# A change to a kernel

A Trainium2 kernel in raw Bass. Each change is traced through the code before it is run; then its result is given, and at the end why.

## The inputs

From the reference program:

~~~python
kernel_name = 'mk_recurrent_d2_jaxref_r8_4292d5'
~~~

The reference program's inputs, by name, type and shape:

~~~text
L0_attn_q: float32 [8, 512, 128]
L0_attn_W_query: float32 [16, 128, 8]
L0_attn_W_key: float32 [16, 128, 8]
L0_attn_W_val: float32 [16, 128, 8]
L0_attn_W_out: float32 [16, 8, 128]
L0_ffn_norm_w: float32 [128]
L0_ffn_w_macro: float32 [4, 128]
L0_ffn_w_micro: float32 [4, 2, 128]
L0_ffn_w1: float32 [8, 256, 128]
L0_ffn_w2: float32 [8, 128, 256]
L1_attn_random_phases: float32 [128]
L1_attn_W_mag: float32 [128, 128]
L1_attn_b_mag: float32 [128]
L1_attn_W_q: float32 [128, 128]
L1_attn_b_q: float32 [128]
L1_attn_ln_g: float32 [512]
L1_attn_ln_b: float32 [512]
L1_attn_W1: float32 [256, 512]
L1_attn_b1: float32 [256]
L1_attn_W2: float32 [128, 256]
L1_attn_b2: float32 [128]
L1_ffn_router_w: float32 [8, 128]
L1_ffn_w1: float32 [128, 1024]
L1_ffn_w2: float32 [1024, 128]
~~~

## The kernel

This version passes the check below. Parts that the changes do not touch are left out, as marked.

~~~python
from contextlib import ExitStack
import numpy as np
import concourse.bass as bass
from concourse import mybir
F32 = mybir.dt.float32
F32R = mybir.dt.float32r
BF16 = mybir.dt.bfloat16
ALU = mybir.AluOpType
ACT = mybir.ActivationFunctionType
AX = mybir.AxisListType
P = 128
B, S, D = 8, 512, 128
NT = S // P
H, HD = 16, 8
HJ = H // 2
PIECES = 3
Q_PART = (0, 0, 0, 1, 1, 2)
K_PART = (0, 1, 2, 0, 1, 0)
ROWS = len(Q_PART) * HD
STACK_Q = ((0, 0, 0, 3), (3 * HD, 1, 0, 2), (5 * HD, 2, 0, 1))
STACK_K = ((0, 0, 1, 3), (3 * HD, 0, 1, 2), (5 * HD, 0, 0, 1))
STACK_DMAS = 2 * (len(STACK_Q) + len(STACK_K)) + 2
E0, F0 = 8, 256
C0 = E0 * F0 // P
LOOPS = 2
GROUPS = 4
E1 = 8
G1 = 2 * D
CTX = 4
ROUND = float(1.5 * 2 ** 23)
TWO_PI_A = 6.28125
TWO_PI_B = float(2 * np.pi - 6.28125)
PI_BELOW = 3.1415925
MAG = 2.5
FIRST = dict(ident=128, wq=128, wk=128, wv=128, wr=GROUPS + E0, norm_w=1, phases=1, b_mag=1, b_q=1,
             ln_g=CTX, ln_b=CTX, lower=128, pos=S)
SECOND = dict(wo=128, w_mag=128, w_q=128, w2m=G1, wr1=E1, w1m=CTX * G1)
def columns(widths, name):
    at = 0
    for n, w in widths.items():
        if n == name:
            return slice(at, at + w)
        at += w
def build(nc, x, first, second, w1, w2, v1, v2, rows, out):
    ctx = ExitStack()
    with ctx:
        def sb(name, shape, dt=F32):
            return ctx.enter_context(nc.sbuf_tensor(name, shape, dt))
        def psum(name, shape, dt=F32):
            return ctx.enter_context(nc.psum_tensor(name, shape, dt))
        c_first = sb("c_first", [P, sum(FIRST.values())])
        c_second = sb("c_second", [P, sum(SECOND.values())])
        def f_(name):
            return c_first[:, columns(FIRST, name)]
        def g_(name):
            return c_second[:, columns(SECOND, name)]
# ... lines 57 to 61 left out
        w1_hi, w1_lo = sb("w1_hi", [P, C0 * P], F32R), sb("w1_lo", [P, C0 * P], F32R)
# ... lines 63 to 125 left out
        scr = [nc.dram_tensor(f"scr_{n}", [PIECES, 2, HD * HJ, S], BF16).ap() for n in "qk"]
        scr_m = nc.dram_tensor("scr_m", [2, PIECES * HJ, S], BF16).ap()
        zeros = nc.dram_tensor("zeros", [PIECES, HJ, S], BF16).ap()
        ps_s = psum("ps_s", [P, 4, S])
        ps_u = psum("ps_u", [P, 2, S])
        ps_y = psum("ps_y", [P, S])
        ps_m = psum("ps_m", [P, S])
        ps_u16 = ps_u[:, 0, :].bitcast(BF16)
        y_bank = (ps_y, ps_m)
        def y2_bank(ex):
            return (ps_y[:, :], ps_m[:, :], ps_u[:, 0, :], ps_u[:, 1, :])[ex % 4 if ex < 7 else 0]
        def u_bank(loop, c):
            if loop == 0 and c < HEAD_CHUNKS:
                return ps_s[:, c, :]
            ring = (ps_u[:, 0, :], ps_u[:, 1, :], ps_y[:, :])
            return ring[c % 3] if c < 12 else ring[c % 2]
        def last_bank(t):
            return ps_m if t < NT // 2 else ps_u[:, 1, :]
        def sem(name):
            return ctx.enter_context(nc.semaphore(name))
        first_in, second_in, v_in = sem("first_in"), sem("second_in"), sem("v_in")
        w_in = sem("w_in")
        x_in, stored, zeroed = sem("x_in"), sem("stored"), sem("zeroed")
# ... lines 149 to 154 left out
        for name in (
            "nstats_ok nrstd_ok nz_ok nssq_ok nzs_ok nzT_ps nT_ok qkv_ps part_ok rest_ok parts_ok v_ok "
            "scr_out stack_in x_used ssq_ok rstd_ok zs_ok z_ok zT_ps xT_ok hi_ok lo_ok lg_ps lg_ok lt_in lt_ok "
            "cw_ok u_ps h_ok y_ps yc_ok za_ok zc_ok s1_ps max_ok mp_ok mpt_ps mpt_ok m_out early_shift late_shift s2_ps p_ok "
            "pv_ps o_ok oN_ps on_ok onT_ps hT_ok att_ps gate_ok x1_ok stats_ok yn_ok ynb_ok mq_ps r_ok b_ok abs_ok head_T_ps head_xT_ok head_hi_ok head_lo_ok head_lg_ps head_u_ps tg_ok ph_ok "
            "sc_ok acc_ok inv_in mem_ok f_ps a_ok sg_in sg_ok c01_ok rot_in ri_ok sq_ok g_ps var_ok ga_ok "
            "ge_ok gT_ps gT_ok mlp_ps share_ok out_ok dve pool"
        ).split():
            body[name] = sem(name)
        numbers = sorted(int(s.num) for s in body.values())
        assert numbers[-1] - numbers[0] == len(numbers) - 1
        w = type("W", (), body)
        shifted = (w.early_shift, w.late_shift)
        ACT_SHARES = 3
        HEAD_CHUNKS = 2
        POOL_SQUARES = range(0, 6)
        UNITS = 2 * H
        ROUND_UNITS = UNITS // 2
        ORDER = [half * HJ + 2 * g + a for g in range(4) for half in range(2) for a in range(2)]
        after = {}
        for n in range(UNITS):
            r_ = n % ROUND_UNITS
            if n < ROUND_UNITS:
                at = (0, (2, 4, 6, 8)[r_] if r_ < 4 else 9 + r_)
            else:
                at = (1, (-1, -1, 3, 6, 8)[r_] if r_ < 5 else 7 + r_)
            after.setdefault(at, []).append(n)
        block = ctx.enter_context(nc.Block())
        @block.sync
        def _(e):
            def stack(in_body):
                for which in range(2):
                    e.wait_ge(w.parts_ok, which + 1)
# ... lines 188 to 192 left out
                for which in range(2):
                    for half in range(2):
                        dst = k_st if which else q_st[:, half]
                        for pattern in (STACK_K if which else STACK_Q):
                            row, first_part, step, n = pattern
# ... lines 198 to 207 left out
            def shift(r):
                e.wait_ge(w.mpt_ok, r + 1)
                e.dma_start(scr_m[r], mpt[:, :]).then_inc(w.m_out, 16)
                e.wait_ge(w.m_out, 16 * (r + 1))
                src = scr_m[r].rearrange("(p g h a) n -> p g h a n", g=2, h=2, a=2)
                for half in range(2):
                    at = 64 * half + ROWS
                    for g in range(2):
                        e.dma_start(q_st[at:at + PIECES, half, 4 * r + 2 * g:4 * r + 2 * g + 2, :], src[:, g, half]
                                    ).then_inc(shifted[r], 16)
            def gather():
                e.wait_ge(met, 4)
                e.nop().then_inc(met, -4)
                e.sem_clear(range(numbers[0], numbers[-1] + 1))
                for n in go:
                    e.sem_inc(go[n], 1)
# ... lines 224 to 233 left out
            e.dma_start(w2_sb[:, :, :], w2.rearrange("p (c d) -> p c d", c=C0)).then_inc(v_in, 16)
            e.dma_start(v2_sb[:, :, :], v2.rearrange("p (c d) -> p c d", c=E1)).then_inc(v_in, 16)
            e.wait_ge(w.stack_in, 16 * STACK_DMAS)
            e.sem_inc(stored, 16)
# ... lines 238 to 251 left out
        def meet(e, name):
            e.drain().then_inc(met, 1)
            e.wait_ge(go[name], 1)
            e.nop().then_inc(go[name], -1)
        @block.tensor
        def _(e):
            def transposed(src, dst, idt, done):
                for t in range(NT):
                    i = e.transpose(dst(t), src(t), idt)
                i.then_inc(done, 1)
            def next_T(in_body):
                e.wait_ge(w.nz_ok, 1)
                if in_body:
                    e.wait_ge(w.p_ok, 2 * 4 * NT)
                transposed(lambda t: z[:, t, :], lambda t: ps_s[:, 3, t * P:(t + 1) * P], ident, w.nzT_ps)
            def next_q():
                e.wait_ge(w.nT_ok, 1)
                e.matmul(ps_s[:, 0, :], wq, nT[:, :], start=True, stop=True).then_inc(w.qkv_ps, 1)
            def next_k():
                e.matmul(ps_s[:, 1, :], wk, nT[:, :], start=True, stop=True).then_inc(w.qkv_ps, 1)
            def next_v():
                for t in range(NT):
                    i = e.matmul(ps_s[:, 2, t * P:(t + 1) * P], nT[:, t * P:(t + 1) * P], wv, start=True, stop=True)
                i.then_inc(w.qkv_ps, 1)
            def unit(n):
                if n >= 2:
                    e.wait_ge(w.max_ok, n - 1)
                elif n:
                    e.wait_ge(w.lg_ok, 1)
                else:
                    e.wait_ge(w.h_ok, HEAD_CHUNKS)
                half, j = ORDER[n // 2] // HJ, ORDER[n // 2] % HJ
                for a in range(2):
                    t = 2 * (n % 2) + a
                    i = e.matmul(ps_s[:, t, :], q_st[:, half, j, t * P:(t + 1) * P], k_st[:, j, :],
                                 start=True, stop=True)
                i.then_inc(w.s1_ps, 1)
            def shift_rows(r):
                e.wait_ge(w.mp_ok, r + 1)
                e.wait_ge(w.h_ok, C0 * (r + 1))
                transposed(lambda t: mp[:, t, :], lambda t: ps_u16[0:PIECES * HJ, t * P:(t + 1) * P],
                           ident_b[:, :], w.mpt_ps)
            def logits(bank, done):
                for t in range(NT):
                    i = e.matmul(bank[:, t * 12:(t + 1) * 12], xT[:, t * P:(t + 1) * P], wr, start=True, stop=True)
                i.then_inc(done, 1)
            def first_chunk(u, c, low_ready, done):
                cols = slice(c * P, (c + 1) * P)
                e.matmul(u, w1_hi[:, cols], x_hi[:, :], start=True, stop=False)
                e.matmul(u, w1_lo[:, cols], x_hi[:, :], start=False, stop=False)
                if low_ready is not None:
                    e.wait_ge(low_ready, 1)
                e.matmul(u, w1_hi[:, cols], x_lo[:, :], start=False, stop=True).then_inc(done, 1)
            def head_T():
                e.wait_ge(w.nzs_ok, 1)
                transposed(lambda t: zs[:, t, :], lambda t: ps_s[:, 3, t * P:(t + 1) * P], ident, w.head_T_ps)
            def head_logits():
                e.wait_ge(w.head_xT_ok, 1)
                logits(ps_s[:, 2, :], w.head_lg_ps)
            def head_chunks():
                e.wait_ge(w.head_hi_ok, 1)
                for c in range(HEAD_CHUNKS):
                    first_chunk(u_bank(0, c), c, w.head_lo_ok if c == 0 else None, w.head_u_ps)
            def second_product(bank, n, ex, t, weights, per):
                for c in range(per):
                    m = per * ex + c
                    i = e.matmul(bank[:, t * P:(t + 1) * P], hid[:, m, t * P:(t + 1) * P], weights[:, m, :],
                                 start=c == 0, stop=c == per - 1)
                if t == NT - 1 or (n < LOOPS and ex == E0 - 1 and t == NT // 2 - 1):
                    i.then_inc(w.y_ps, 1)
            e.wait_ge(first_in, 16)
            next_T(False)
# ... lines 324 to 333 left out
            for c in range(CTX):
                e.matmul(ps_m[:, 0:G1], hid[:, 8, c * P:(c + 1) * P], w1m[:, c, :], start=c == 0, stop=False)
            e.matmul(ps_m[:, 0:G1], ones[0:1, :], rows_sb[:, 0:G1], start=False, stop=True)
            i = e.matmul(ps_m[:, G1:G1 + D], ones[0:1, :], rows_sb[:, G1:G1 + D], start=True, stop=True)
            i.then_inc(set_act, 1)
            e.wait_ge(v_in, 32)
            meet(e, "pe")
            with e.Fori(0, B):
                for loop in range(LOOPS):
                    if loop:
                        for m in after[(1, -1)]:
                            unit(m)
                        for t in range(NT):
                            e.wait_ge(w.zs_ok, t + 1)
                            i = e.transpose(ps_m[:, t * P:(t + 1) * P], zs[:, t, :], ident)
                        i.then_inc(w.zT_ps, 1)
                        e.wait_ge(w.xT_ok, 1)
                        logits(ps_m, w.lg_ps)
                        e.wait_ge(w.hi_ok, 1)
                        e.wait_ge(w.mpt_ok, 1)
                    for i_ in range(0 if loop else HEAD_CHUNKS, C0):
                        n = C0 * loop + i_
                        if i_ >= 3:
                            e.wait_ge(w.h_ok, n - 2 if i_ < 14 else n - 1)
                        first_chunk(u_bank(loop, i_), i_, w.lo_ok if n == C0 else None, w.u_ps)
                        for m in after.get((loop, i_), ()):
                            unit(m)
                    for ex in range(E0):
                        e.wait_ge(w.h_ok, C0 * loop + 2 * ex + 2)
                        if ex == 1 and loop:
                            e.wait_ge(w.lg_ok, 2)
                        if ex >= 2:
                            e.wait_ge(w.yc_ok, (E0 - 2) * loop + ex - 1)
                        if ex == E0 - 1:
                            shift_rows(loop)
                        for t in range(NT):
                            bank = last_bank(t) if ex == E0 - 1 else y_bank[ex % 2]
                            second_product(bank, loop, ex, t, w2_sb, 2)
                            if t % 2:
                                for m in after.get((loop, C0 + 2 * ex + t // 2), ()):
                                    unit(m)
                def heads(g):
                    return [(0, 2 * g), (0, 2 * g + 1), (1, 2 * g), (1, 2 * g + 1)]
                def scores(v, pair):
                    g, kt = v // NT, v % NT
                    if v == 0:
                        e.wait_ge(w.max_ok, UNITS - 1 + pair)
                        e.wait_ge(w.early_shift, 64)
                    else:
                        e.wait_ge(w.p_ok, 2 * (v - 1) + pair + 1)
                    if g == 2 and kt == 0:
                        e.wait_ge(w.late_shift, 64)
                    for a in range(2):
                        half, j = heads(g)[2 * pair + a]
                        i = e.matmul(ps_s[:, 2 * pair + a, :], k_st[:, j, kt * P:(kt + 1) * P], q_st[:, half, j, :],
                                     start=True, stop=True)
                    i.then_inc(w.s2_ps, 1)
                def values(v):
                    g, kt = v // NT, v % NT
                    e.wait_ge(w.p_ok, 2 * v + 2)
                    if kt == 0:
                        if g >= 2:
                            e.wait_ge(w.o_ok, g - 1)
                        elif g == 1:
                            e.wait_ge(w.z_ok, 2 * NT * LOOPS)
                        else:
                            e.wait_ge(w.mpt_ok, 2)
                    for a, (half, j) in enumerate(heads(g)):
                        i = e.matmul(ps_u[32 * a:32 * a + 32, g % 2, :], v_aug[:, kt * H + HJ * half + j, :],
                                     probs[:, v % 2, a, :], start=kt == 0, stop=kt == NT - 1,
                                     tile_position=(0, 32 * a))
                    i.then_inc(w.pv_ps, 1)
                def back(g):
                    e.wait_ge(w.o_ok, g + 1)
                    if g:
                        e.wait_ge(w.on_ok, g)
                    else:
                        e.wait_ge(w.z_ok, 2 * NT * LOOPS)
                    transposed(lambda t: o_sb[:, t * P:(t + 1) * P], lambda t: ps_m[:, t * P:(t + 1) * P],
                               ident, w.oN_ps)
                scores(0, 0)
                scores(0, 1)
                for v in range(4 * NT):
                    if v + 1 < 4 * NT:
                        scores(v + 1, 0)
                        scores(v + 1, 1)
                    values(v)
                    if v % NT == 1 and v > NT:
                        back(v // NT - 1)
                next_T(True)
                back(3)
                next_q()
                e.wait_ge(w.on_ok, 4)
                transposed(lambda t: on[:, t, :, :].rearrange("p g k -> p (g k)"),
                           lambda t: ps_m[:, t * P:(t + 1) * P], ident, w.onT_ps)
                e.wait_ge(w.hT_ok, 1)
                for t in range(NT):
                    i = e.matmul(ps_y[:, t * P:(t + 1) * P], hT[:, t * P:(t + 1) * P], wo, start=True, stop=True)
                i.then_inc(w.att_ps, 1)
                next_k()
                next_v()
                for t in range(NT):
                    e.wait_ge(w.yn_ok, t + 1)
                    i = e.transpose(ps_m[:, t * P:(t + 1) * P], yn[:, t, :], ident)
                i.then_inc(w.zT_ps, 1)
                e.wait_ge(w.xT_ok, LOOPS)
                e.wait_ge(w.o_ok, 4)
                e.matmul(ps_u[:, 0, :], w_mag, xT[:, :], start=True, stop=True).then_inc(w.mq_ps, 1)
                for t in range(NT):
                    i = e.matmul(ps_m[:, t * E1:(t + 1) * E1], xT[:, t * P:(t + 1) * P], wr1,
                                 start=True, stop=True)
                i.then_inc(w.lg_ps, 1)
                e.matmul(ps_u[:, 1, :], w_q, xT[:, :], start=True, stop=True).then_inc(w.mq_ps, 1)
                e.wait_ge(w.hi_ok, LOOPS)
                e.wait_ge(w.rest_ok, 2)
                e.wait_ge(w.part_ok, 2)
                for i_ in range(E1):
                    if i_ == 2:
                        e.wait_ge(w.v_ok, 1)
                    if i_ >= 4:
                        e.wait_ge(w.r_ok, i_ - 3)
                    u, cols = ps_s[:, i_ % 4, :], slice(i_ * P, (i_ + 1) * P)
                    e.matmul(u, v1_hi[:, cols], x_hi[:, :], start=True, stop=False)
                    e.matmul(u, v1_lo[:, cols], x_hi[:, :], start=False, stop=False)
                    if i_ == 0:
                        e.wait_ge(w.lo_ok, LOOPS)
                    e.matmul(u, v1_hi[:, cols], x_lo[:, :], start=False, stop=True).then_inc(w.f_ps, 1)
                def second_of(ex):
                    if ex in POOL_SQUARES:
                        e.wait_ge(w.b_ok, ex + 1)
                    else:
                        e.wait_ge(w.a_ok, ex + 1 - len(POOL_SQUARES))
                    if ex < 4:
                        e.wait_ge((w.x1_ok, w.sg_in, w.tg_ok, w.ph_ok)[ex], 1)
                    elif ex < 7:
                        e.wait_ge(w.yc_ok, (E0 - 2) * LOOPS + ex - 3)
                    else:
                        e.wait_ge(w.share_ok, 2)
                    for t in range(NT):
                        second_product(y2_bank(ex), LOOPS, ex, t, v2_sb, 1)
                second_of(0)
                second_of(1)
                e.wait_ge(w.r_ok, E1)
                e.wait_ge(w.c01_ok, 2)
                for t in range(NT):
                    for c in range(2):
                        e.matmul(ps_s[:, t, 0:G1 + 1], ctxt[:, c, t * P:(t + 1) * P], w1g[:, c, :],
                                 start=c == 0, stop=False)
                second_of(2)
                second_of(3)
                e.wait_ge(w.sq_ok, 3)
                for t in range(NT):
# ... lines 486 to 489 left out
                for t in range(NT):
                    for c in range(2, CTX):
                        i = e.matmul(ps_s[:, t, 0:G1 + 1], ctxt[:, c, t * P:(t + 1) * P], w1g[:, c, :],
                                     start=False, stop=c == CTX - 1)
                i.then_inc(w.g_ps, 1)
                second_of(4)
                second_of(5)
                for t in range(NT):
                    e.wait_ge(w.ge_ok, t + 1)
                    if t == 0:
                        e.wait_ge(w.ga_ok, NT)
                    for c in range(2):
                        i = e.transpose(ps_s[:, c, t * P:(t + 1) * P], ga[:, t, c * P:(c + 1) * P], ident)
                i.then_inc(w.gT_ps, 1)
                head_T()
                second_of(6)
                head_logits()
                e.wait_ge(w.gT_ok, 1)
                e.wait_ge(w.share_ok, 1)
                for t in range(NT):
                    for c in range(2):
                        i = e.matmul(ps_u[:, 1, t * P:(t + 1) * P], gT[:, c, t * P:(t + 1) * P], w2m[:, c, :],
                                     start=c == 0, stop=c == 1)
                i.then_inc(w.mlp_ps, 1)
                second_of(7)
                head_chunks()
                meet(e, "pe")
        @block.scalar
        def _(e):
            a = e.activation
            def next_T():
                e.wait_ge(w.nzT_ps, 1)
                e.copy(nT[:, :], ps_s[:, 3, :]).then_inc(w.nT_ok, 1)
            def next_first():
                for which in range(2):
                    e.wait_ge(w.qkv_ps, which + 1)
                    e.copy(parts[:, which, 0, :], ps_s[:, which, :]).then_inc(w.part_ok, 1)
            def next_second():
                for which in range(2):
                    e.wait_ge(w.rest_ok, which + 1)
                    e.copy(parts[:, which, 1, :], rest[:, which, :]).then_inc(w.part_ok, 1)
            def head_xT():
                e.wait_ge(w.head_T_ps, 1)
                a(xT[:, :], ps_s[:, 3, :], ACT.Copy, scale=f_("norm_w")).then_inc(w.head_xT_ok, 1)
            def weighted(n, ex, dst, bank):
                e.wait_ge(w.y_ps, (E0 + 1) * n + ex + 1)
                for t in range(NT):
                    i = a(dst[:, t, :], bank[:, t * P:(t + 1) * P], ACT.Copy, scale=cw[:, t, ex:ex + 1])
                i.then_inc(w.yc_ok, 1)
            next_T()
            next_first()
# ... lines 541 to 549 left out
            with e.Fori(0, B):
                for loop in range(LOOPS):
                    if loop:
                        e.wait_ge(w.zT_ps, 1)
                        a(xT[:, :], ps_m[:, :], ACT.Copy, scale=f_("norm_w")).then_inc(w.xT_ok, 1)
                    for i in range(C0):
                        if i == 4:
                            e.wait_ge(w.lt_in, loop + 1)
                            a(lt[:, :, :], ld[:, :, :], ACT.Tanh, scale=0.5).then_inc(w.lt_ok, 1)
                        if loop or i >= HEAD_CHUNKS:
                            e.wait_ge(w.u_ps, C0 * loop + i + 1 - HEAD_CHUNKS)
                        a(hid[:, i, :], u_bank(loop, i), ACT.Silu).then_inc(w.h_ok, 1)
                    e.wait_ge(w.cw_ok, loop + 1)
                    for ex in range(E0 - 2):
                        n = (E0 - 2) * loop + ex
                        if n >= 2:
                            e.wait_ge(w.za_ok, n - 1)
                        weighted(loop, ex, part_y[:, n % 2], y_bank[ex % 2])
                    e.wait_ge(w.mpt_ps, loop + 1)
                    if loop:
                        e.wait_ge(w.m_out, 16)
                    e.copy(mpt[:, :], ps_u16[0:PIECES * HJ, 0:S]).then_inc(w.mpt_ok, 1)
                for v in range(4 * NT):
                    if v >= 2:
                        e.wait_ge(w.pv_ps, v - 1)
                    for pair in range(2):
                        e.wait_ge(w.s2_ps, 2 * v + pair + 1)
                        a(probs[:, v % 2, 2 * pair:2 * pair + 2, :], ps_s[:, 2 * pair:2 * pair + 2, :], ACT.Exp,
                          scale=float(HD) ** -0.5).then_inc(w.p_ok, 1)
                next_T()
# ... lines 580 to 583 left out
                next_first()
                e.wait_ge(w.zT_ps, LOOPS)
                e.copy(xT[:, :], ps_m[:, :]).then_inc(w.xT_ok, 1)
                next_second()
                e.wait_ge(w.mq_ps, 1)
                a(tg, ps_u[:, 0, :], ACT.Tanh, bias=b_mag_half[:, :], scale=0.5).then_inc(w.tg_ok, 1)
                def relu(i):
                    e.wait_ge(w.f_ps, i + 1)
                    a(hid[:, i, :], ps_s[:, i % 4, :], ACT.Relu).then_inc(w.r_ok, 1)
                e.wait_ge(w.acc_ok, 1)
                a(acc[:, :], acc[:, :], ACT.Sqrt, bias=tiny[:, :], scale=MAG).then_inc(w.inv_in, 1)
                for i in range(E1):
                    relu(i)
                e.wait_ge(w.ph_ok, 2)
                a(ph_abs, phq, ACT.Abs).then_inc(w.abs_ok, 1)
                a(sq, phq, ACT.Sin).then_inc(w.sc_ok, 1)
                e.wait_ge(w.abs_ok, 1)
                a(cq, ph_abs, ACT.Sin, bias=half_pi[:, :], scale=-1.0).then_inc(w.sc_ok, 1)
                a(squares[:, 2, :], xT[:, :], ACT.Square).then_inc(w.sq_ok, 1)
                for c in range(2):
                    e.wait_ge(w.mem_ok, c + 1)
                    a(squares[:, c, :], mem[:, c, :], ACT.Square).then_inc(w.sq_ok, 1)
                e.wait_ge(w.cw_ok, LOOPS + 1)
                e.wait_ge(w.x1_ok, 1)
                base = (E0 - 2) * LOOPS
                for ex in range(ACT_SHARES):
                    n = base + ex
                    if ex:
                        e.wait_ge(w.za_ok, base)
                    weighted(LOOPS, ex, part_y[:, n % 2] if ex else gate, y2_bank(ex))
                for t in range(NT):
                    e.wait_ge(w.ga_ok, t + 1)
                    a(ga[:, t, :], ga[:, t, :], ACT.Gelu).then_inc(w.ge_ok, 1)
                e.wait_ge(w.gT_ps, 1)
                e.copy(gT[:, :, :], ps_s[:, 0:2, :]).then_inc(w.gT_ok, 1)
                e.wait_ge(w.c01_ok, 2)
                head_xT()
                e.wait_ge(w.share_ok, E1 - ACT_SHARES)
                a(gate[:, :, :], gate[:, :, :], ACT.Silu).then_inc(w.gate_ok, 1)
                meet(e, "act")
        @block.gpsimd
        def _(e):
            count = [0]
            def link(ins):
                count[0] += 1
                ins.then_inc(w.pool, 1)
                e.wait_ge(w.pool, count[0])
            def power(dst, src, scale, eps, done):
                link(e.tensor_scalar(dst, src, scale, eps, ALU.mult, ALU.add))
                e.tensor_tensor(dst, dst, minus_half[:, :], ALU.pow).then_inc(done, 1)
            def next_norms():
                e.wait_ge(w.nstats_ok, 1)
                power(rstd_n[:, :], mv_n[:, :, 1], 1.0, 1e-5, w.nrstd_ok)
                e.wait_ge(w.nssq_ok, 1)
                power(rstd_n[:, :], ssq[:, :], 1.0 / D, 1e-6, w.nrstd_ok)
# ... lines 639 to 642 left out
            with e.Fori(0, B):
                count[0] = 0
                e.tensor_copy(xin[:, :, :], x_next[:, :, :]).then_inc(w.x_used, 1)
                def accumulate(n, ex, dst, last_in):
                    e.wait_ge(w.yc_ok, n + 1)
                    link_in = e.tensor_tensor(dst[:, :, :], dst[:, :, :], part_y[:, n % 2], ALU.add)
                    link_in.then_inc(w.za_ok, 1)
                for loop in range(LOOPS):
                    if loop:
                        e.wait_ge(w.ssq_ok, 1)
                        power(rstd[:, :], ssq[:, :], 1.0 / D, 1e-6, w.rstd_ok)
                        e.wait_ge(w.zs_ok, NT)
                    for ex in range(E0 - 2):
                        n = (E0 - 2) * loop + ex
                        if ex:
                            e.wait_ge(w.za_ok, n)
                        accumulate(n, ex, z, n)
                e.wait_ge(w.z_ok, 2 * NT * LOOPS)
                e.tensor_copy(gate[:, :, :], z[:, :, :]).then_inc(w.zc_ok, 1)
                next_norms()
                e.wait_ge(w.stats_ok, 1)
                power(rstd[:, :], mv[:, :, 1], 1.0, 1e-5, w.rstd_ok)
                e.wait_ge(w.xT_ok, LOOPS)
                e.tensor_tensor(ctxt[:, 0, :], xT[:, :], cos_phi[:, :], ALU.mult).then_inc(w.c01_ok, 1)
                e.wait_ge(w.sg_in, 1)
                e.tensor_tensor(le[:, :, 0:E1], euler[:, :].rearrange("p (t x) -> p t x", t=NT),
                                ld[:, :, 0:E1], ALU.pow).then_inc(w.sg_ok, 1)
                e.tensor_tensor(ctxt[:, 1, :], xT[:, :], sin_phi[:, :], ALU.mult).then_inc(w.c01_ok, 1)
                for i in POOL_SQUARES[:4]:
# ... lines 672 to 677 left out
                for which in range(2):
                    e.wait_ge(w.part_ok, which + 3)
                    e.tensor_tensor(parts[:, which, 2, :], rest[:, which, :], parts[:, which, 1, :], ALU.subtract
                                    ).then_inc(w.parts_ok, 1)
                e.tensor_tensor(yn[:, :, :], yn[:, :, :], b2_all[:, :].unsqueeze(1).to_broadcast([P, NT, D]), ALU.add
                                ).then_inc(w.ynb_ok, 1)
                for i in POOL_SQUARES[4:]:
                    e.wait_ge(w.r_ok, i + 1)
                    e.tensor_tensor(hid[:, i, :], hid[:, i, :], hid[:, i, :], ALU.mult).then_inc(w.b_ok, 1)
                base = (E0 - 2) * LOOPS
                for ex in range(1, ACT_SHARES):
                    n = base + ex
                    if ex == 2:
                        e.wait_ge(w.var_ok, 1)
                        power(rstd[:, :], var[:, :], 1.0, 1e-5, w.rstd_ok)
                    e.wait_ge(w.yc_ok, n + 1)
                    if ex > 1:
                        e.wait_ge(w.za_ok, n - 1)
                    e.tensor_tensor(gate[:, :, :], gate[:, :, :], part_y[:, n % 2], ALU.add).then_inc(w.za_ok, 1)
                meet(e, "pool")
        @block.vector
        def _(e):
            setup = [0]
            def step(ins):
                setup[0] += 1
                ins.then_inc(set_up, 1)
                e.wait_ge(set_up, setup[0])
            tt, ts, stt = e.tensor_tensor, e.tensor_scalar, e.scalar_tensor_tensor
            count = [0]
            def link(ins):
                count[0] += 1
                ins.then_inc(w.dve, 1)
                e.wait_ge(w.dve, count[0])
            def reduce_turns(chain, x_, t_):
                chain(ts(t_, x_, float(1 / (2 * np.pi)), ROUND, ALU.mult, ALU.add))
                chain(ts(t_, t_, ROUND, None, ALU.subtract))
                chain(stt(x_, t_, -TWO_PI_A, x_, ALU.mult, ALU.add))
                chain(stt(x_, t_, -TWO_PI_B, x_, ALU.mult, ALU.add))
            def norm_stats(src, bn, m, done):
                for t in range(NT):
                    i = e.bn_stats(bn[:, t, :], src[:, t, :])
                link(i)
                for t in range(NT):
                    i = e.bn_aggr(m[:, t, :], bn[:, t, :])
                i.then_inc(done, 1)
            def norm_apply(src, dst, m, r, done):
                for t in range(NT):
                    i = ts(dst[:, t, :], src[:, t, :], m[:, t, 0:1], r[:, t:t + 1], ALU.subtract, ALU.mult)
                i.then_inc(done, 1)
            def sum_squares(done):
                for t in range(NT):
                    i = e.tensor_tensor_reduce(zs[:, t, :], z[:, t, :], z[:, t, :], 1.0, 0.0, ALU.mult,
                                               ALU.add, ssq[:, t:t + 1])
                i.then_inc(done, 1)
            def rms_apply(r, done):
                for t in range(NT):
                    i = ts(zs[:, t, :], z[:, t, :], r[:, t:t + 1], None, ALU.mult)
                i.then_inc(done, 1)
            def next_norms():
                e.wait_ge(x_in, 16)
                e.nop().then_inc(x_in, -16)
                norm_stats(x_next, bn6_n, mv_n, w.nstats_ok)
                e.wait_ge(w.nrstd_ok, 1)
                norm_apply(x_next, z, mv_n, rstd_n, w.nz_ok)
                e.wait_ge(w.nz_ok, 1)
                sum_squares(w.nssq_ok)
                e.wait_ge(w.nrstd_ok, 2)
                rms_apply(rstd_n, w.nzs_ok)
            def split_x(n, ready, hi_ok, lo_ok):
                e.wait_ge(ready, n)
                e.tensor_copy(x_hi[:, :], xT[:, :]).then_inc(hi_ok, 1)
                e.wait_ge(hi_ok, n)
                tt(x_lo[:, :], xT[:, :], x_hi[:, :].bitcast(F32), ALU.subtract).then_inc(lo_ok, 1)
            def next_rest():
                for which in range(2):
                    e.wait_ge(w.part_ok, which + 1)
                    tt(rest[:, which, :], ps_s[:, which, :], parts[:, which, 0, :], ALU.subtract
                       ).then_inc(w.rest_ok, 1)
            def next_third():
                for which in range(2):
                    e.wait_ge(w.part_ok, which + 3)
                    tt(parts[:, which, 2, :], rest[:, which, :], parts[:, which, 1, :], ALU.subtract
                       ).then_inc(w.parts_ok, 1)
            def next_v():
                e.wait_ge(w.qkv_ps, 3)
                e.tensor_copy(v_aug[:, :, 0:HD], ps_s[:, 2, :].rearrange("p (a v) -> p a v", v=HD)
                              ).then_inc(w.v_ok, 1)
# ... lines 765 to 813 left out
            def bcast(v, n):
                return v.unsqueeze(2).to_broadcast([P, NT, n])
# ... lines 816 to 830 left out
            def router0_ranks(loop):
                pair = lg[:, :, 4:12].rearrange("p t (g e) -> p t g e", e=2)
                e.wait_ge(w.lg_ok, loop + 1)
                tt(first_wins[:, :, :], pair[:, :, :, 0], pair[:, :, :, 1], ALU.is_ge)
                rank_of(lg[:, :, 0:4], 4, low4.unsqueeze(1).to_broadcast([P, NT, 4, 4]))
# ... lines 836 to 855 left out
            def max_of(n):
                e.wait_ge(w.s1_ps, n + 1)
                t = 2 * (n % 2)
                e.tensor_reduce(smax[:, t:t + 2, n // 2], ps_s[:, t:t + 2, :], AX.X, ALU.max).then_inc(w.max_ok, 1)
            def negated_maxima(r):
                e.wait_ge(w.max_ok, ROUND_UNITS * (r + 1))
                if r:
                    e.wait_ge(w.mpt_ps, r)
                sm = smax[:, :, HJ * r:HJ * (r + 1)]
                link(ts(mp[:, :, 0:HJ], sm, -1.0, None, ALU.mult))
                link(stt(mrest[:, :, :], sm, -1.0, mp[:, :, 0:HJ], ALU.mult, ALU.subtract))
                link(e.tensor_copy(mp[:, :, HJ:2 * HJ], mrest[:, :, :]))
                tt(mp[:, :, 2 * HJ:3 * HJ], mrest[:, :, :], mp[:, :, HJ:2 * HJ], ALU.subtract
                   ).then_inc(w.mp_ok, 1)
            with e.Fori(0, B):
                count[0] = 0
                for loop in range(LOOPS):
                    if loop:
                        split_x(1, w.xT_ok, w.hi_ok, w.lo_ok)
                    router0_a(loop)
                    first_unit = ROUND_UNITS * loop + loop
                    max_of(first_unit)
                    router0_ranks(loop)
                    max_of(first_unit + 1)
                    router0_b(loop)
                    for n in range(first_unit + 2, ROUND_UNITS * (loop + 1)):
                        max_of(n)
                    negated_maxima(loop)
                    e.wait_ge(w.za_ok, (E0 - 2) * (loop + 1))
                    e.wait_ge(w.cw_ok, loop + 1)
                    for ex in range(E0 - 2, E0):
                        for t in range(NT):
                            if ex == E0 - 2 and t == 0:
                                e.wait_ge(w.y_ps, (E0 + 1) * loop + ex + 1)
                            if ex == E0 - 1:
                                e.wait_ge(w.z_ok, 2 * NT * loop + NT)
                                e.wait_ge(w.y_ps, (E0 + 1) * loop + ex + 1 + t // (NT // 2))
                            bank = last_bank(t) if ex == E0 - 1 else y_bank[ex % 2]
                            stt(z[:, t, :], bank[:, t * P:(t + 1) * P], cw[:, t, ex:ex + 1], z[:, t, :],
                                ALU.mult, ALU.add).then_inc(w.z_ok, 1)
                    e.wait_ge(w.z_ok, 2 * NT * (loop + 1))
                    if loop == 0:
                        sum_squares(w.ssq_ok)
                        max_of(ROUND_UNITS)
                        e.wait_ge(w.rstd_ok, 1)
                        for t in range(NT):
                            ts(zs[:, t, :], z[:, t, :], rstd[:, t:t + 1], None, ALU.mult).then_inc(w.zs_ok, 1)
                for g in range(4):
                    e.wait_ge(w.pv_ps, NT * (g + 1))
                    if g:
                        e.wait_ge(w.oN_ps, g)
                    e.tensor_copy(o_sb[:, :], ps_u[:, g % 2, :]).then_inc(w.o_ok, 1)
                    e.wait_ge(w.oN_ps, g + 1)
                    src = ps_m[:, :].rearrange("p (a k) -> p a k", k=32)
# ... lines 910 to 932 left out
                split_x(LOOPS, w.xT_ok, w.hi_ok, w.lo_ok)
                e.wait_ge(w.lg_ps, LOOPS)
                ts(ld[:, :, 0:E1], ps_m[:, 0:NT * E1].rearrange("p (t x) -> p t x", t=NT), -1.0, None, ALU.mult
                   ).then_inc(w.sg_in, 1)
# ... lines 937 to 942 left out
                e.wait_ge(w.mq_ps, 2)
                stt(phq, ps_u[:, 1, :], f_("b_q"), phi[:, :], ALU.add, ALU.add).then_inc(w.ph_ok, 1)
                e.wait_ge(w.ph_ok, 1)
                reduce_turns(link, phq, turns)
                ts(phq, phq, PI_BELOW, -PI_BELOW, ALU.min, ALU.max).then_inc(w.ph_ok, 1)
                def squared(i):
                    e.wait_ge(w.r_ok, i + 1)
                    tt(hid[:, i, :], hid[:, i, :], hid[:, i, :], ALU.mult).then_inc(w.a_ok, 1)
# ... lines 951 to 967 left out
                rk = rank_of(lg[:, :, 0:E1], E1, low8.unsqueeze(1).to_broadcast([P, NT, E1, E1]))
                link(stt(cw[:, :, :], rk, 1.5, lg[:, :, 0:E1], ALU.is_lt, ALU.mult))
                link(e.tensor_reduce(wsum[:, :], cw[:, :, :], AX.X, ALU.add))
                link(ts(wsum[:, :], wsum[:, :], 1e-20, None, ALU.add))
                link(e.reciprocal(wsum[:, :], wsum[:, :]))
                tt(cw[:, :, :], cw[:, :, :], bcast(wsum[:, :], E1), ALU.mult).then_inc(w.cw_ok, 1)
                squared(6)
                squared(7)
                e.wait_ge(w.g_ps, 1)
                link(e.tensor_copy(stat[:, :, :], ps_s[:, :, G1:G1 + 2]))
                link(tt(var[:, :], stat[:, :, 0], stat[:, :, 0], ALU.mult))
                tt(var[:, :], stat[:, :, 1], var[:, :], ALU.subtract).then_inc(w.var_ok, 1)
                e.wait_ge(w.rstd_ok, 3)
                for t in range(NT):
                    stt(ga[:, t, :], ps_s[:, t, 0:G1], rstd[:, t:t + 1], b1_all[:, :], ALU.mult, ALU.add
                        ).then_inc(w.ga_ok, 1)
                def share(ex):
                    if ex == ACT_SHARES:
                        e.wait_ge(w.za_ok, (E0 - 2) * LOOPS + ACT_SHARES - 1)
                        e.wait_ge(w.cw_ok, LOOPS + 1)
                    else:
                        e.wait_ge(w.share_ok, ex - ACT_SHARES)
                    e.wait_ge(w.y_ps, (E0 + 1) * LOOPS + ex + 1)
                    for t in range(NT):
                        i = stt(gate[:, t, :], y2_bank(ex)[:, t * P:(t + 1) * P], cw[:, t, ex:ex + 1],
                                gate[:, t, :], ALU.mult, ALU.add)
                    i.then_inc(w.share_ok, 1)
                share(3)
                split_x(1, w.head_xT_ok, w.head_hi_ok, w.head_lo_ok)
                for ex in range(4, 7):
                    share(ex)
                e.wait_ge(stored, 16)
                e.nop().then_inc(stored, -16)
                e.wait_ge(w.mlp_ps, 1)
                e.wait_ge(w.ynb_ok, 1)
                link(tt(of, ps_u[:, 1, :], ynf, ALU.add))
                share(7)
                e.wait_ge(w.gate_ok, 2)
                link(tt(of, of, gf, ALU.mult))
                tt(of, of, x1f, ALU.add).then_inc(w.out_ok, 1)
                meet(e, "dve")
_INPUTS = ("x", "first", "second", "w1", "w2", "v1", "v2", "rows")
def _layouts(i):
    a = {k: np.asarray(v) for k, v in i.items()}
    by_half = lambda v: v.reshape(2, HJ, D, HD).transpose(2, 0, 3, 1).reshape(D, D)
    column = lambda v: v.reshape(-1, P).T
    first = dict(
# ... lines 1015 to 1017 left out
        wv=a["L0_attn_W_val"].transpose(1, 0, 2).reshape(D, D),
        wr=np.concatenate([a["L0_ffn_w_macro"], a["L0_ffn_w_micro"].reshape(E0, D)]).T,
        norm_w=column(a["L0_ffn_norm_w"]),
        phases=column(a["L1_attn_random_phases"]),
# ... lines 1022 to 1028 left out
def kernel(**inputs):
# ... lines 1030 to 1056 left out
    for name in _INPUTS:
        v = np.ascontiguousarray(arrays[name])
        sent[f"in_{name}"] = v
        args.append(nc.dram_tensor(f"in_{name}", v.shape, mybir.dt.from_np(v.dtype), kind="ExternalInput").ap())
    args.append(nc.dram_tensor("out_0", (B, S, D), F32, kind="ExternalOutput").ap())
# ... lines 1062 to 1064 left out
~~~

## The check

Each version is built for the chip and then run in the instruction-level simulator with its race detector on. The run must end, and the outputs must be finite and agree with the reference within bounds. A version can fail by a data race, a semaphore race, a deadlock, NaN or inf, wrong values, a read of memory that it has not written, or a refusal by the build. The simulator fills memory that was never written with NaN and refuses most reads of bytes that still belong to an earlier tile. The race detector takes semaphore waits and drains, with what follows from them, as order. Queue order serves between TensorE's matmuls and transposes, except in the row-tile case below; on another engine it does not order a compute instruction's write after an earlier compute instruction's read, whatever the distance. It also counts as data races, when nothing orders them, two engines on one PSUM bank and 32-partition quadrant, reads included; two matmuls from different row tiles of one tiling mode into one bank and quadrant; and two Pool instructions in which different Q7 cores both read or both write the same 16 partitions, the cores being counted from each operand's start partition. A wait on an engine's compute instruction covers its earlier compute instructions. Most reads of SBUF or PSUM bytes last written under another tensor's name are refused, padding included.

## Change 1, to the kernel above

~~~diff
--- before.py
+++ after.py
@@ -135,8 +135,8 @@
         def y2_bank(ex):
             return (ps_y[:, :], ps_m[:, :], ps_u[:, 0, :], ps_u[:, 1, :])[ex % 4 if ex < 7 else 0]
         def u_bank(loop, c):
-            if loop == 0 and c < HEAD_CHUNKS:
-                return ps_s[:, c, :]
+            if loop == 0 and c < 3:
+                return ps_s[:, (0, 1, 3)[c], :]
             ring = (ps_u[:, 0, :], ps_u[:, 1, :], ps_y[:, :])
             return ring[c % 3] if c < 12 else ring[c % 2]
         def last_bank(t):
@@ -165,8 +165,9 @@
         assert numbers[-1] - numbers[0] == len(numbers) - 1
         w = type("W", (), body)
         shifted = (w.early_shift, w.late_shift)
+        DVE_SHARES = 3
         ACT_SHARES = 3
-        HEAD_CHUNKS = 2
+        HEAD_CHUNKS = 4
         POOL_SQUARES = range(0, 6)
         UNITS = 2 * H
         ROUND_UNITS = UNITS // 2
@@ -273,13 +274,17 @@
                 for t in range(NT):
                     i = e.matmul(ps_s[:, 2, t * P:(t + 1) * P], nT[:, t * P:(t + 1) * P], wv, start=True, stop=True)
                 i.then_inc(w.qkv_ps, 1)
+            def keep_busy(bank, n):
+                for _ in range(n):
+                    e.matmul(bank, w1_hi[:, 0:P], w1_hi[:, 0:S], start=True, stop=True)
             def unit(n):
                 if n >= 2:
                     e.wait_ge(w.max_ok, n - 1)
                 elif n:
                     e.wait_ge(w.lg_ok, 1)
+                    e.wait_ge(w.h_ok, 3)
                 else:
-                    e.wait_ge(w.h_ok, HEAD_CHUNKS)
+                    e.wait_ge(w.h_ok, 2)
                 half, j = ORDER[n // 2] // HJ, ORDER[n // 2] % HJ
                 for a in range(2):
                     t = 2 * (n % 2) + a
@@ -343,6 +348,8 @@
                     if loop:
                         for m in after[(1, -1)]:
                             unit(m)
+                        e.wait_ge(w.mpt_ok, 1)
+                        keep_busy(ps_u[:, 0, :], 8)
                         for t in range(NT):
                             e.wait_ge(w.zs_ok, t + 1)
                             i = e.transpose(ps_m[:, t * P:(t + 1) * P], zs[:, t, :], ident)
@@ -353,8 +360,9 @@
                         e.wait_ge(w.mpt_ok, 1)
                     for i_ in range(0 if loop else HEAD_CHUNKS, C0):
                         n = C0 * loop + i_
-                        if i_ >= 3:
-                            e.wait_ge(w.h_ok, n - 2 if i_ < 14 else n - 1)
+                        if loop or i_ >= 6:
+                            if i_ >= 3:
+                                e.wait_ge(w.h_ok, n - 2 if i_ < 14 else n - 1)
                         first_chunk(u_bank(loop, i_), i_, w.lo_ok if n == C0 else None, w.u_ps)
                         for m in after.get((loop, i_), ()):
                             unit(m)
@@ -362,8 +370,10 @@
                         e.wait_ge(w.h_ok, C0 * loop + 2 * ex + 2)
                         if ex == 1 and loop:
                             e.wait_ge(w.lg_ok, 2)
-                        if ex >= 2:
-                            e.wait_ge(w.yc_ok, (E0 - 2) * loop + ex - 1)
+                        if 2 <= ex < E0 - DVE_SHARES + 2:
+                            e.wait_ge(w.yc_ok, (E0 - DVE_SHARES) * loop + ex - 1)
+                        elif ex >= 2:
+                            e.wait_ge(w.z_ok, NT * (DVE_SHARES * loop + ex - 1 - E0 + DVE_SHARES))
                         if ex == E0 - 1:
                             shift_rows(loop)
                         for t in range(NT):
@@ -395,7 +405,7 @@
                         if g >= 2:
                             e.wait_ge(w.o_ok, g - 1)
                         elif g == 1:
-                            e.wait_ge(w.z_ok, 2 * NT * LOOPS)
+                            e.wait_ge(w.z_ok, DVE_SHARES * NT * LOOPS)
                         else:
                             e.wait_ge(w.mpt_ok, 2)
                     for a, (half, j) in enumerate(heads(g)):
@@ -408,7 +418,7 @@
                     if g:
                         e.wait_ge(w.on_ok, g)
                     else:
-                        e.wait_ge(w.z_ok, 2 * NT * LOOPS)
+                        e.wait_ge(w.z_ok, DVE_SHARES * NT * LOOPS)
                     transposed(lambda t: o_sb[:, t * P:(t + 1) * P], lambda t: ps_m[:, t * P:(t + 1) * P],
                                ident, w.oN_ps)
                 scores(0, 0)
@@ -432,6 +442,7 @@
                 i.then_inc(w.att_ps, 1)
                 next_k()
                 next_v()
+                keep_busy(ps_s[:, 3, :], 10)
                 for t in range(NT):
                     e.wait_ge(w.yn_ok, t + 1)
                     i = e.transpose(ps_m[:, t * P:(t + 1) * P], yn[:, t, :], ident)
@@ -466,7 +477,7 @@
                     if ex < 4:
                         e.wait_ge((w.x1_ok, w.sg_in, w.tg_ok, w.ph_ok)[ex], 1)
                     elif ex < 7:
-                        e.wait_ge(w.yc_ok, (E0 - 2) * LOOPS + ex - 3)
+                        e.wait_ge(w.yc_ok, (E0 - DVE_SHARES) * LOOPS + ex - 3)
                     else:
                         e.wait_ge(w.share_ok, 2)
                     for t in range(NT):
@@ -504,6 +515,7 @@
                 head_T()
                 second_of(6)
                 head_logits()
+                second_of(7)
                 e.wait_ge(w.gT_ok, 1)
                 e.wait_ge(w.share_ok, 1)
                 for t in range(NT):
@@ -511,7 +523,7 @@
                         i = e.matmul(ps_u[:, 1, t * P:(t + 1) * P], gT[:, c, t * P:(t + 1) * P], w2m[:, c, :],
                                      start=c == 0, stop=c == 1)
                 i.then_inc(w.mlp_ps, 1)
-                second_of(7)
+                e.wait_ge(w.share_ok, 4)
                 head_chunks()
                 meet(e, "pe")
         @block.scalar
@@ -560,8 +572,8 @@
                             e.wait_ge(w.u_ps, C0 * loop + i + 1 - HEAD_CHUNKS)
                         a(hid[:, i, :], u_bank(loop, i), ACT.Silu).then_inc(w.h_ok, 1)
                     e.wait_ge(w.cw_ok, loop + 1)
-                    for ex in range(E0 - 2):
-                        n = (E0 - 2) * loop + ex
+                    for ex in range(E0 - DVE_SHARES):
+                        n = (E0 - DVE_SHARES) * loop + ex
                         if n >= 2:
                             e.wait_ge(w.za_ok, n - 1)
                         weighted(loop, ex, part_y[:, n % 2], y_bank[ex % 2])
@@ -605,7 +617,7 @@
                     a(squares[:, c, :], mem[:, c, :], ACT.Square).then_inc(w.sq_ok, 1)
                 e.wait_ge(w.cw_ok, LOOPS + 1)
                 e.wait_ge(w.x1_ok, 1)
-                base = (E0 - 2) * LOOPS
+                base = (E0 - DVE_SHARES) * LOOPS
                 for ex in range(ACT_SHARES):
                     n = base + ex
                     if ex:
@@ -652,12 +664,12 @@
                         e.wait_ge(w.ssq_ok, 1)
                         power(rstd[:, :], ssq[:, :], 1.0 / D, 1e-6, w.rstd_ok)
                         e.wait_ge(w.zs_ok, NT)
-                    for ex in range(E0 - 2):
-                        n = (E0 - 2) * loop + ex
+                    for ex in range(E0 - DVE_SHARES):
+                        n = (E0 - DVE_SHARES) * loop + ex
                         if ex:
                             e.wait_ge(w.za_ok, n)
                         accumulate(n, ex, z, n)
-                e.wait_ge(w.z_ok, 2 * NT * LOOPS)
+                e.wait_ge(w.z_ok, DVE_SHARES * NT * LOOPS)
                 e.tensor_copy(gate[:, :, :], z[:, :, :]).then_inc(w.zc_ok, 1)
                 next_norms()
                 e.wait_ge(w.stats_ok, 1)
@@ -684,7 +696,7 @@
                 for i in POOL_SQUARES[4:]:
                     e.wait_ge(w.r_ok, i + 1)
                     e.tensor_tensor(hid[:, i, :], hid[:, i, :], hid[:, i, :], ALU.mult).then_inc(w.b_ok, 1)
-                base = (E0 - 2) * LOOPS
+                base = (E0 - DVE_SHARES) * LOOPS
                 for ex in range(1, ACT_SHARES):
                     n = base + ex
                     if ex == 2:
@@ -881,19 +893,17 @@
                     for n in range(first_unit + 2, ROUND_UNITS * (loop + 1)):
                         max_of(n)
                     negated_maxima(loop)
-                    e.wait_ge(w.za_ok, (E0 - 2) * (loop + 1))
+                    e.wait_ge(w.za_ok, (E0 - DVE_SHARES) * (loop + 1))
                     e.wait_ge(w.cw_ok, loop + 1)
-                    for ex in range(E0 - 2, E0):
+                    for ex in range(E0 - DVE_SHARES, E0):
                         for t in range(NT):
-                            if ex == E0 - 2 and t == 0:
-                                e.wait_ge(w.y_ps, (E0 + 1) * loop + ex + 1)
-                            if ex == E0 - 1:
-                                e.wait_ge(w.z_ok, 2 * NT * loop + NT)
-                                e.wait_ge(w.y_ps, (E0 + 1) * loop + ex + 1 + t // (NT // 2))
+                            if ex > E0 - DVE_SHARES:
+                                e.wait_ge(w.z_ok, NT * (DVE_SHARES * loop + ex - E0 + DVE_SHARES))
+                            e.wait_ge(w.y_ps, (E0 + 1) * loop + ex + 1 + (t // (NT // 2) if ex == E0 - 1 else 0))
                             bank = last_bank(t) if ex == E0 - 1 else y_bank[ex % 2]
                             stt(z[:, t, :], bank[:, t * P:(t + 1) * P], cw[:, t, ex:ex + 1], z[:, t, :],
                                 ALU.mult, ALU.add).then_inc(w.z_ok, 1)
-                    e.wait_ge(w.z_ok, 2 * NT * (loop + 1))
+                    e.wait_ge(w.z_ok, DVE_SHARES * NT * (loop + 1))
                     if loop == 0:
                         sum_squares(w.ssq_ok)
                         max_of(ROUND_UNITS)
@@ -983,7 +993,7 @@
                         ).then_inc(w.ga_ok, 1)
                 def share(ex):
                     if ex == ACT_SHARES:
-                        e.wait_ge(w.za_ok, (E0 - 2) * LOOPS + ACT_SHARES - 1)
+                        e.wait_ge(w.za_ok, (E0 - DVE_SHARES) * LOOPS + ACT_SHARES - 1)
                         e.wait_ge(w.cw_ok, LOOPS + 1)
                     else:
                         e.wait_ge(w.share_ok, ex - ACT_SHARES)
@@ -994,14 +1004,13 @@
                     i.then_inc(w.share_ok, 1)
                 share(3)
                 split_x(1, w.head_xT_ok, w.head_hi_ok, w.head_lo_ok)
-                for ex in range(4, 7):
+                for ex in range(4, E1):
                     share(ex)
                 e.wait_ge(stored, 16)
                 e.nop().then_inc(stored, -16)
                 e.wait_ge(w.mlp_ps, 1)
                 e.wait_ge(w.ynb_ok, 1)
                 link(tt(of, ps_u[:, 1, :], ynf, ALU.add))
-                share(7)
                 e.wait_ge(w.gate_ok, 2)
                 link(tt(of, of, gf, ALU.mult))
                 tt(of, of, x1f, ALU.add).then_inc(w.out_ok, 1)
~~~

### Trace

1. The diff, in order.
 - `u_bank`: loop 0 chunks 0, 1, 2 go to `ps_s` banks 0, 1, 3. Chunk 3 falls to the ring, `ps_u[:, 0]`.
 - `DVE_SHARES = 3` is new. `HEAD_CHUNKS` goes from 2 to 4.
 - `keep_busy` is new. `unit`: n = 1 also waits `h_ok` 3, and n = 0 waits `h_ok` 2.
 - Loop 1 start: a `mpt_ok` wait and 8 dummy matmuls into `ps_u[:, 0]`.
 - Chunk loop: loop 0 waits on `h_ok` only from `i_ >= 6`.
 - Second products: `yc_ok` for ex 2 to 6, `z_ok` for ex 7.
 - `values`/`back`: `z_ok` totals become 24. 10 dummy matmuls go into `ps_s[:, 3]`.
 - Tail on PE: the `yc_ok` base changes, `second_of(7)` moves before the mlp, and `share_ok` 4 is awaited before `head_chunks`.
 - ACT and Pool take 5 experts per loop. DVE takes experts 5, 6, 7 with a `z_ok` link between them. `share(7)` moves before the `mlp_ps` wait.

2. Do the new head banks clash at the end of a body? `head_chunks` writes `ps_s` 0, 1, 3 and `ps_u` 0. Banks 0 and 1 were last read by the `gT` copy, and PE waits `gT_ok` 1. Bank 3 was read by `head_xT`, and `head_logits` waits `head_xT_ok`. `ps_u` 0 holds `y2_bank(6)`, read by `share(6)`. The increments are share(3) = 1, share(4) = 2, share(5) = 3, share(6) = 4, so `e.wait_ge(w.share_ok, 4)` closes it. The set-up call of `head_chunks` lies among lines left out.

3. Does the moved `second_of(7)` stall? It writes `ps_y` after `share_ok` 2, which is share(4), the reader of `y2_bank(4) = ps_y`. share(4) needs `head_xT`, whose inputs `gT_ps` and `head_T_ps` precede on PE. `share(7)` waits `share_ok` 4 and `y_ps` 26, both issued before the mlp. ACT's gate Silu waits `share_ok` 5, which then arrives. No cycle there.

4. Chunk counts in loop 0. PE issues chunks 4 to 15, 12 increments of `u_ps`. ACT waits i + 1 - 4: chunk 4 needs 1 and chunk 15 needs 12. In loop 1, i = 0 needs 13, the first chunk of that loop. Banks: chunk 4 goes to `ps_u` 1, chunk 5 to `ps_y`, chunk 6 to `ps_u` 0 with `h_ok` 4, meaning chunk 3 has been read. Chunk 7 waits `h_ok` 5 (chunk 4 read). These agree.

5. Attention units and the schedule `after`. H = 16, so UNITS = 32 and ROUND_UNITS = 16. For n < 16 the keys are `(0, (2, 4, 6, 8)[r_] if r_ < 4 else 9 + r_)`: unit 0 at (0, 2), unit 1 at (0, 4), units 2 and 3 at (0, 6) and (0, 8), units 4 to 15 at (0, 13) to (0, 24). The diff leaves this table alone.

6. Which keys are visited? The chunk loop is `for i_ in range(0 if loop else HEAD_CHUNKS, C0)` with `after.get((loop, i_), ())`. With the old value 2, loop 0 began at `i_ = 2` and met unit 0. With 4 it runs 4 to 15. The expert part visits C0 + 2 * ex + t // 2, from 16 to 31. Is (0, 2) fetched elsewhere? The only other use is `after[(1, -1)]`, and `head_chunks` calls no `unit`. So unit 0 is never issued, in any batch.

7. Effect on the first trips. Unit 1 at `i_ = 4` waits `lg_ok` 1 and `h_ok` 3, writes `ps_s` banks 2 and 3 and raises `s1_ps` to 1. `max_of(0)` on DVE waits `s1_ps` 1 and reads banks 0 and 1, which still hold chunks 0 and 1: stale but written. Does this collide with ACT's Silu reads of those banks? Unit 1 came after `h_ok` 3, so those reads are done. Unit 2 writes banks 0 and 1 after `max_ok` 1, so it follows that reduction. The `lg_ok` increment is not printed (router0_a).

8. Middle trips: `max_of(n)` waits `s1_ps` n + 1, now supplied by unit n + 1. Unit n + 1 waits `max_ok` n, supplied by `max_of(n - 1)`. Unit 3 for instance needs `max_ok` 2, given by `max_of(1)`, which needs `s1_ps` 2 from unit 2. The chain moves, with each maximum taken from a bank pair whose next writer waits for it. No bank conflict appears.

9. Last trip of round 0. Units 1 to 15 give 15 increments. DVE runs `for n in range(first_unit + 2, ROUND_UNITS * (loop + 1))`, ending in `max_of(15)`, which waits `s1_ps` 16. The 16th increment can only come from unit 16, at key (1, -1), at the start of loop 1 on PE.

10. Can PE reach loop 1? Unit 15 is at (0, 24), ex = 4. At ex = 7 PE meets `e.wait_ge(w.z_ok, NT * (DVE_SHARES * loop + ex - 1 - E0 + DVE_SHARES))` = 4 * (7 - 1 - 8 + 3) = 4. `z_ok` is raised only by DVE's `stt`, after `negated_maxima(0)`, which follows `max_of(15)`. Behind that, `shift_rows(0)` waits `mp_ok` 1, also from `negated_maxima(0)`. PE waits for DVE at ex = 7, and DVE waits for PE's 16th unit. Neither can move.

11. Is something else sure to fail earlier? Expert products before the stop: ex 0 in `ps_y` comes after chunk 15's wait `h_ok` 14, beyond chunk 11, the last `ps_y` chunk. ex 2 to 6 wait `yc_ok` 1 to 5, so the bank's ACT reader two experts back is done. ACT's `weighted` for n >= 2 waits `za_ok` n - 1, and Pool gives that. ACT then waits `mpt_ps` 1, which never comes.

12. Remaining places, briefly. `keep_busy` into `ps_u` 0 sits behind `mpt_ok` 1, so the `ps_u16` copy is done. Its operands, `w1_hi` columns 0 to 127 and 0 to 511, lie inside 2048 columns, and the output is one 512-column bank. The `ps_s` 3 use follows `nT_ok`, taken in `next_q`. Both come after the stop.

13. Weighing: the dropped unit 0 also leaves shifted maxima, but no output is produced for comparison before the first batch stalls. The stall is certain on every schedule: 15 increments against a wait for 16, with the next unit behind PE's own wait for `z_ok` 4. The forecast is a deadlock in the first batch, loop 0, with PE at expert 7 and DVE at `max_of(15)`.

Verdict before the run: it deadlocks (chance of passing: 2 in 100).

### Result

The version deadlocked.

~~~text
DeadlockException: Deadlock detected!
simulate(): machine quiescent with 24 timeline(s) still parked — deadlock:
  core 0 I-107: parked on SemWait { wait: SyncWait { sync_type: semaphore, id: 155, ant_name: Some("mpt_ok"), wait_mode: sem_ge_imm, wait_value: Some(1), wait_reg: None }, receive_overhead_ns: 0 }
  core 0 I-1123: parked on SemWait { wait: SyncWait { sync_type: semaphore, id: 154, ant_name: Some("mpt_ps"), wait_mode: sem_ge_imm, wait_value: Some(1), wait_reg: None }, receive_overhead_ns: 8 }
  core 0 I-1393: parked on SemWait { wait: SyncWait { sync_type: semaphore, id: 132, ant_name: Some("ssq_ok"), wait_mode: sem_ge_imm, wait_value: Some(1), wait_reg: None }, receive_overhead_ns: 35 }
[cut]
~~~

## Trying a fix

Steps 6, 9 and 10 found it: unit 0 sits at unvisited key (0, 2). The message fits: `mpt_ps` 1 and `ssq_ok` 1 lie behind DVE's stall, and `mpt_ok` 1 behind that copy. Unit 0 needs a visited key no later than unit 1's, hence (0, 4).

~~~diff
--- before.py
+++ after.py
@@ -177,5 +177,5 @@
             r_ = n % ROUND_UNITS
             if n < ROUND_UNITS:
-                at = (0, (2, 4, 6, 8)[r_] if r_ < 4 else 9 + r_)
+                at = (0, (4, 4, 6, 8)[r_] if r_ < 4 else 9 + r_)
             else:
                 at = (1, (-1, -1, 3, 6, 8)[r_] if r_ < 5 else 7 + r_)
~~~

Units 0 and 1 are both issued after chunk 4, in that order, so units 0 to 15 give `s1_ps` 16 before expert 7. Unit 0 waits `h_ok` 2 and unit 1 `h_ok` 3, both raised before ACT's `lt_in` wait, so no cycle forms. The recounted `z_ok`, `yc_ok` and `share_ok` totals agree. The remaining risk is a second fault in left-out lines, such as the set-up use of `ps_u` bank 0 or an old expert count. Chance of passing: 86 in 100.

The patched version passed the check.

The run confirms that the fault was the skipped key and that no second failure shows in the check; the patched version was not run on a chip. The patch cures it. All of the change stays; unit 0 only follows chunk 4 in the queue instead of chunk 2. The remark in the forecast on left-out lines was a guess, named there as a risk, and the pass does not single those lines out.

## Why change 1 failed

The rule is a count: where each increment adds 1, a wait for at least 16 needs 16 increments that do not themselves lie behind that wait. Here the sixteenth could only come from unit 16, which PE reaches in loop 1, after its own wait for `z_ok` 4. This follows from the printed code. Before the change `HEAD_CHUNKS = 2` started loop 0 exactly at key 2, where unit 0 was filed.

A chip would hang too (not run): the Trainium skill's hang page names unsatisfiable semaphore waits as a cause.

The trace in hindsight. Steps 6, 9 and 10 decided it, and recounted they hold, as do the `u_ps` values 12 and 13, `y_ps` 26 and `share_ok` 5.

Step 3 is false in "both issued before the mlp": `y_ps` 26 is, but `share_ok` 4 is raised by DVE's `share(6)`, and by the mlp PE has waited only for `share_ok` 2 (in `second_of(7)`). Its conclusion of no cycle stands, and the patched version ran through that place.

Step 13 is false in "shifted maxima". `max_of(n)` reads bank pair n % 2, and for n from 1 to 14 that pair holds unit n's own scores, because unit n + 1 writes the other pair and unit n + 2 waits for `max_ok` n + 1. In the failing version only `max_of(0)` reads stale data. The forecast does not rest on this.

The router lines behind `lg_ok` in step 7 were rightly marked as not printed. Steps 2, 3 and 12 concern code after the stop, which the failing run never reached; the patched version reached it and passed.

To carry over. When a change moves the start of a loop that also looks up scheduled work by its index, check that every key of the table is still visited, and count the semaphore increments that the consumer then needs.
